# A change to a kernel

A Trainium2 kernel in raw Bass. Each change is traced through the code before it is run; then its result is given, and at the end why.

## The inputs

From the reference program:

~~~python
kernel_name = 'mk_xattn_ffn_d1_seqx_r4_6cc75c'
~~~

The reference program's inputs, by name, type and shape:

~~~text
x: float32 [4, 512, 512]
ctx_2048: float32 [4, 1601, 512]
L0_xattn_q_w: float32 [512, 512]
L0_xattn_q_b: float32 [512]
L0_xattn_k_w: float32 [512, 512]
L0_xattn_k_b: float32 [512]
L0_xattn_v_w: float32 [512, 512]
L0_xattn_v_b: float32 [512]
L0_xattn_k_img_w: float32 [512, 512]
L0_xattn_k_img_b: float32 [512]
L0_xattn_v_img_w: float32 [512, 512]
L0_xattn_v_img_b: float32 [512]
L0_xattn_o_w: float32 [512, 512]
L0_xattn_o_b: float32 [512]
L0_xattn_norm_q_w: float32 [512]
L0_xattn_norm_k_w: float32 [512]
L0_xattn_norm_k_img_w: float32 [512]
L0_ffn_router_w: float32 [32, 512]
L0_ffn_e_bias: float32 [32]
L0_ffn_W_gate: float32 [32, 512, 256]
L0_ffn_W_up: float32 [32, 512, 256]
L0_ffn_W_down: float32 [32, 256, 512]
L0_ffn_shared_gate: float32 [512, 512]
L0_ffn_shared_up: float32 [512, 512]
L0_ffn_shared_down: float32 [512, 512]
~~~

## The kernel

This version passes the check below. Parts that the changes do not touch are left out, as marked.

~~~python
from contextlib import ExitStack
import numpy as np
import concourse.bass as bass
from concourse import mybir
ALU = mybir.AluOpType
ACT = mybir.ActivationFunctionType
F32 = mybir.dt.float32
F16 = mybir.dt.float16
U32 = mybir.dt.uint32
P = 128
BASE = 16512
B, L, D = 4, 512, 512
T = B * L
NC = D // P
HEADS, HD = 16, 32
NG = HEADS // 4
# ... lines 17 to 22 left out
QT = L // P
# ... lines 24 to 42 left out
E, TOPK, CAP, I = 32, 4, 80, 256
GRP, TOPG = 8, 3
NT = T // P
I2 = 512
NI = I2 // P
TROW = D + E
DUMMY = P
# ... lines 50 to 54 left out
SG, SU, SD = range(3)
# ... lines 56 to 73 left out
        self.ident = at("ident", 202 * KB_, [P, P], F16)
# ... lines 75 to 84 left out
        self.swt = [self.sg, self.su, self.sd]
# ... lines 86 to 88 left out
        self.x1s = [at(f"x1s{i}", o * KB_, [P, 4, D], F32) for i, o in enumerate((74, 82, 90, 100))]
        self.hs = at("hs", 182 * KB_, [P, 2, NI, D], F16)
# ... lines 91 to 105 left out
        self.before = at("before", 73 * KB_ + 512, [P, P], F16)
# ... lines 107 to 124 left out
def attention_program(nc, m, d, x1_dram, x2_dram, table, out):
    with ExitStack() as ctx:
        def event(name):
            return ctx.enter_context(nc.semaphore(name))
        wts, keys, vals, quer, attn, nums, work = (
            m.wts, m.keys, m.vals, m.quer, m.attn, m.nums, m.work)
        sel, mxrow, vec, raw, hl0, rcp, ident = (
# ... lines 132 to 134 left out
        swt, sstage, x2t = m.swt, m.sstage, m.x2t
        ps = ctx.enter_context(nc.psum_tensor("ps", [P, 8, 512], F32))
# ... lines 137 to 146 left out
        xs = [halves(11), halves(19)]
# ... lines 148 to 165 left out
        st6, mv, rs, rs2 = small[:, 6:12], small[:, 12:14], small[:, 14:15], small[:, 15:16]
# ... lines 167 to 173 left out
        NUM, DEN, TURN, XTURN = 6, 7, 4, 5
# ... lines 175 to 199 left out
        n_norm, n_hi, n_lo, n_turn, n_out = (event("n_norm"), event("n_hi"), event("n_lo"), event("n_turn"),
                                             event("n_out"))
        s_tab, s_x2 = [event("s_tab0"), event("s_tab1")], [event("s_x20"), event("s_x21")]
# ... lines 203 to 208 left out
        def upto(eng, sem, n):
            if n > 0:
                eng.wait_ge(sem, n)
# ... lines 212 to 234 left out
        def _(sp):
# ... lines 236 to 241 left out
            def load_x(bb, b):
                sp.dma_start(xraw, d["x"][b * L:(b + 1) * L, :].rearrange("(j p) n -> p j n", p=P)).then_inc(s_x, 16)
# ... lines 244 to 248 left out
            def residual(q, b, j):
                if j >= 2:
                    sp.wait_ge(n_norm, xn(q, j - 2))
                upto(sp, s_st[j % 2], 16 * ((q * QT + j) // 2))
                sp.dma_start(xres[j % 2], d["x"][b * L + j * P:b * L + (j + 1) * P, :]).then_inc(s_xres[j % 2], 16)
            def store(q, b, j):
                sp.wait_ge(o_out, xn(q, j))
                sp.dma_start(x1_dram[b * L + j * P:b * L + (j + 1) * P, :], xres[j % 2]).then_inc(s_st[j % 2], 16)
            def store_norm(q, b, j):
                sp.wait_ge(n_norm, xn(q, j))
                sp.dma_start(table[b * L + j * P:b * L + (j + 1) * P, 0:D], xn2[j % 2]).then_inc(s_tab[j % 2], 16)
            def store_turned(q, b, j):
                sp.wait_ge(n_out, xn(q, j))
                sp.dma_start(x2_dram[b * L + j * P:b * L + (j + 1) * P, :], x2st[j % 2]).then_inc(s_x2[j % 2], 16)
            def load_turned(b):
                sp.dma_start(x2t[b][:, :, :, :, :].rearrange("p j a c k -> p j (a c k)"),
                             x2_dram[b * L:(b + 1) * L, :].rearrange("(j p) n -> p j n", p=P)).then_inc(s_xt, 16)
            def one_pass(p):
# ... lines 267 to 278 left out
                for bb, b in passes(p):
# ... lines 280 to 283 left out
                    for i in range(SLOTS):
# ... lines 285 to 296 left out
                        if bb == 0 and i == 6:
                            sp.wait_ge(s_z0, 2)
                            zero = mxrow[:, :, :].rearrange("p g q -> p (g q)").bitcast(F32)
                            sp.dma_start(table[T:T + DUMMY, :], zero[:, 0:TROW]).then_inc(s_zero, 16)
# ... lines 301 to 324 left out
                for j in range(2):
                    for sem in (s_st, s_tab, s_x2):
# ... lines 327 to 338 left out
        def _(pool):
            pool.memset(ident[:, :], 0.0).then_inc(s_i0, 1)
# ... lines 341 to 346 left out
            def key_scale(bb, i):
                pool.wait_ge(k_sq, slot(bb, i))
                pool.tensor_scalar(rtmp, ssq[i % 2], 1.0 / D, 1e-6, ALU.mult, ALU.add).then_inc(k_var, 1)
# ... lines 350 to 352 left out
            def x_scale(bb, j):
                pool.wait_ge(x_mv, xn(bb, j))
                pool.tensor_scalar(rs2, mv[:, 1:2], 1.0, 1e-5, ALU.mult, ALU.add).then_inc(x_var, 1)
                pool.wait_ge(x_var, xn(bb, j))
                pool.tensor_tensor(rs, rs2, mhalf, ALU.pow).then_inc(x_rs, 1)
            def out_scale(q, j):
                pool.wait_ge(n_mv, xn(q, j))
                pool.tensor_scalar(rs2n, mvn[j % 2][:, 1:2], 1.0, 1e-5, ALU.mult, ALU.add).then_inc(n_var, 1)
# ... lines 361 to 384 left out
        def _(act):
# ... lines 386 to 388 left out
            def ctx_high(bb, k):
                act.wait_ge(s_raw[k % 2], 16 * loads(bb, k))
                upto(act, v_mm, kvn(bb, k) - 3 if k >= 3 else 0)
                act.copy(hl[k % 3][:, 0, :], raw[:, k % 2, :]).then_inc(c_hi, 1)
# ... lines 393 to 399 left out
            def key_high(bb, i):
                act.wait_ge(k_norm, slot(bb, i))
                upto(act, k_turn, slot(bb, i) - 2 if i >= 2 else 0)
                act.copy(stack[i % 2][:, 0, :], kraw[i % 2]).then_inc(k_hi, 1)
# ... lines 404 to 407 left out
            def x_high(bb, j):
                act.wait_ge(x_norm, xn(bb, j))
                upto(act, x_turn, xn(bb, j) - 2 if j >= 2 else 0)
                act.copy(xs[j % 2][:, 0, :], xnorm).then_inc(x_hi, 1)
            def x_store(bb, j):
                act.wait_ge(x_turn, xn(bb, j))
                act.copy(xt[:, j, :], xturned).then_inc(x_out, 1)
            def out_high(q, g):
                act.wait_ge(a_at, gn(q, g))
                act.copy(attn[:, g, 0, :], nums[:, g, 0, :]).then_inc(a_hi, 1)
            def norm_high(q, j):
                act.wait_ge(n_norm, xn(q, j))
                upto(act, n_turn, xn(q, j) - 2)
                act.copy(xs2[j % 2][:, 0, :], xn2[j % 2]).then_inc(n_hi, 1)
            def norm_store(q, j):
                act.wait_ge(n_turn, xn(q, j))
                upto(act, s_x2[j % 2], 16 * ((q * QT + j) // 2))
                act.copy(x2st[j % 2], ps[:, 7 - j % 2, :].bitcast(F16)).then_inc(n_out, 1)
# ... lines 426 to 460 left out
            def exponentials(bb, b):
                if b > 0:
                    for j in range(2):
                        for sem in (s_st, s_tab, s_x2):
# ... lines 465 to 497 left out
        def _(dve):
            def weight_low(p, w):
                dve.wait_ge(w_hi, 6 * p + W_ORDER.index(w) + 1)
                dve.scalar_tensor_tensor(wts[:, w, 1, :], wstage[w], WS, wts[:, w, 0, :], ALU.mult,
                                         ALU.subtract).then_inc(w_lo, 1)
            def ctx_low(bb, k):
                dve.wait_ge(c_hi, kvn(bb, k))
                dve.tensor_tensor(hl[k % 3][:, 1, :], raw[:, k % 2, :], hl[k % 3][:, 0, :],
                                  ALU.subtract).then_inc(c_lo, 1)
# ... lines 507 to 534 left out
            def key_low(bb, i):
                dve.wait_ge(k_hi, slot(bb, i))
                dve.tensor_tensor(stack[i % 2][:, 1, :], kraw[i % 2], stack[i % 2][:, 0, :],
                                  ALU.subtract).then_inc(k_lo, 1)
# ... lines 539 to 547 left out
            def x_stats(bb, j):
# ... lines 549 to 552 left out
                dve.bn_aggr(mv, st6).then_inc(x_mv, 1)
            def x_normed(bb, j):
                dve.wait_ge(x_rs, xn(bb, j))
                dve.tensor_scalar(xnorm, xraw[:, j, :], mv[:, 0:1], rs, ALU.subtract, ALU.mult).then_inc(x_norm, 1)
            def x_low(bb, j):
                dve.wait_ge(x_hi, xn(bb, j))
                dve.tensor_tensor(xs[j % 2][:, 1, :], xnorm, xs[j % 2][:, 0, :], ALU.subtract).then_inc(x_lo, 1)
            def weigh(q, g):
                dve.wait_ge(a_sel, gn(q, g))
                dve.tensor_tensor(nums[:, g, 1, :], nums[:, g, 1, :], ps[:, NUM, :], ALU.mult).then_inc(a_mi, 1)
                dve.tensor_tensor(nums[:, g, 0, :], nums[:, g, 0, :], ps[:, DEN, :], ALU.mult).then_inc(a_mt, 1)
# ... lines 564 to 567 left out
            def out_low(q, g):
                dve.wait_ge(a_hi, gn(q, g))
                dve.tensor_tensor(attn[:, g, 1, :], nums[:, g, 0, :], attn[:, g, 0, :], ALU.subtract).then_inc(a_lo, 1)
# ... lines 571 to 580 left out
            def out_norm(q, j):
                dve.wait_ge(n_rs, xn(q, j))
                upto(dve, s_tab[j % 2], 16 * ((q * QT + j) // 2))
                dve.tensor_scalar(xn2[j % 2], xres[j % 2], mvn[j % 2][:, 0:1], rsn[j % 2], ALU.subtract,
                                  ALU.mult).then_inc(n_norm, 1)
            def norm_low(q, j):
                dve.wait_ge(n_hi, xn(q, j))
                dve.tensor_tensor(xs2[j % 2][:, 1, :], xn2[j % 2], xs2[j % 2][:, 0, :], ALU.subtract).then_inc(n_lo, 1)
            def ffn_weight(p, i):
                dve.wait_ge(s_fw[i], 16 * (p + 1))
                dve.tensor_scalar(swt[i][:, 0, :], sstage[i][:, :], WS, None, ALU.mult).then_inc(f_whi, 1)
                dve.wait_ge(f_whi, 3 * p + i + 1)
                dve.scalar_tensor_tensor(swt[i][:, 1, :], sstage[i][:, :], WS, swt[i][:, 0, :], ALU.mult,
                                         ALU.subtract).then_inc(f_wlo, 1)
# ... lines 595 to 683 left out
            def maxima(bb):
# ... lines 685 to 698 left out
                for g in range(NG):
                    dve.tensor_scalar(mh[:, g, :, :, 0:2], mx[:, g, :, :, :].rearrange("p h t s -> p t h s"),
                                      -1.0 / SHIFT, None, ALU.mult).then_inc(m_neg, 1)
                dve.wait_ge(m_turn, bb - B + 1)
                dve.tensor_copy(mxrow[:, :, :].rearrange("p g q -> p (g q)"),
                                ps[:, 0:2, :].rearrange("p a n -> p (a n)").bitcast(F16)).then_inc(m_row, 1)
# ... lines 705 to 731 left out
            dve.tensor_scalar(chk[:, 1, :], chk[:, 1, :], 1.0 / SAFE, ODD, ALU.is_lt, ALU.mult).then_inc(f_chk, 1)
# ... lines 733 to 742 left out
        def _(pe):
            PARTS = ((0, 0), (0, 1), (1, 0))
            def product(out, lhs, w, cols=slice(0, P)):
                steps = [(c, a, z) for c in range(NC) for a, z in PARTS]
                for k, (c, a, z) in enumerate(steps):
                    mm = pe.matmul(out, lhs(a, c)[:, cols], wts[:, w, z, c * D:(c + 1) * D],
                                   start=(k == 0), stop=(k == len(steps) - 1))
                return mm
            def mixed(bank, lhs, wt, wi):
                steps = [(c, a, z) for c in range(NC) for a, z in PARTS]
                for k, (c, a, z) in enumerate(steps):
                    for lo, hi, w in ((0, SPLIT, wt), (SPLIT, P, wi)):
                        mm = pe.matmul(ps[lo:hi, bank, :], lhs(a, c)[:, lo:hi], wts[:, w, z, c * D:(c + 1) * D],
# ... lines 756 to 759 left out
            def key(bb, i):
# ... lines 761 to 767 left out
                if i in Q_AT:
# ... lines 769 to 772 left out
                    product(ps[:, bank, :], lambda a, c: xt[:, j, a * D + c * P:a * D + (c + 1) * P], WQ).then_inc(k_mm, 1)
# ... lines 774 to 780 left out
                else:
                    product(ps[:, bank, :], ctx_lhs(k), WK if k > 2 else WKI).then_inc(k_mm, 1)
            def value(bb, k):
# ... lines 784 to 790 left out
                else:
                    if bb % B == 0 and k == 0:
                        pe.wait_ge(w_lo, 6 * (bb // B) + 2)
                    product(ps[:, bank, :], ctx_lhs(k), WV if k > 2 else WVI).then_inc(v_mm, 1)
# ... lines 795 to 802 left out
            def turn_x(bb, j):
# ... lines 804 to 806 left out
                for a in range(2):
                    for c in range(NC):
                        tr = pe.transpose(xturned[:, (a * NC + c) * P:(a * NC + c + 1) * P],
                                          xs[j % 2][:, a, c * P:(c + 1) * P], ident[:, :])
                tr.then_inc(x_turn, 1)
            def spread(bb, q, g):
# ... lines 813 to 817 left out
                for t, bank in ((1, NUM), (0, DEN)):
                    mm = pe.matmul(ps[:, bank, :], sel[:, g, t, :], rcp[:, :], start=True, stop=True)
                mm.then_inc(a_sel, 1)
            def output(q, j):
# ... lines 822 to 829 left out
                if j == 3:
                    pe.wait_ge(n_out, xn(q, 0))
                product(ps[:, 6 + j % 2, :], lambda a, c: attn[:, c, a, j * P:(j + 1) * P], WO).then_inc(o_mm, 1)
            def turn_out(q, j):
                pe.wait_ge(n_lo, xn(q, j))
                if j < 3:
                    pe.wait_ge(o_out, xn(q, j + 1))
                else:
                    pe.wait_ge(n_out, xn(q, 1))
                bank = ps[:, 7 - j % 2, :].bitcast(F16)
                for a in range(2):
                    for c in range(NC):
                        tr = pe.transpose(bank[:, (a * NC + c) * P:(a * NC + c + 1) * P],
                                          xs2[j % 2][:, a, c * P:(c + 1) * P], ident[:, :])
                tr.then_inc(n_turn, 1)
# ... lines 845 to 864 left out
            def score_maxima(bb):
# ... lines 866 to 869 left out
                if bb % B > 0:
                    pe.wait_ge(o_out, xn(out_batch(bb - 1), QT - 1))
                    pe.wait_ge(n_out, xn(out_batch(bb - 1), QT - 1))
                for g in range(NG):
                    for h in range(4):
                        for t in range(QT):
                            k = (g * 4 + h) * QT + t
                            bank = 4 * (k % 2)
                            upto(pe, m_max, n0 + k - 1 if k >= 2 else 0)
                            for c, (a, z) in enumerate(((0, 512), (512, 1024), (1024, TXT), (TXT, TXT + IMG))):
                                for e, (ka, qa) in enumerate(PARTS):
                                    mm = pe.matmul(ps[:, bank + c, 0:z - a],
                                                   quer[h * HD:(h + 1) * HD, g, qa, t * P:(t + 1) * P],
                                                   keys[h * HD:(h + 1) * HD, g, ka, a:z], start=(e == 0), stop=(e == 2))
                            mm.then_inc(m_sc, 1)
                pe.wait_ge(m_neg, (bb - B + 1) * (1 + NG))
                row = ps[:, 0:2, :].rearrange("p a n -> p (a n)").bitcast(F16)
                for g in range(NG):
                    for t in range(QT):
                        at = (g * QT + t) * P
                        tr = pe.transpose(row[:, at:at + P], mh[:, g, t, :, :].rearrange("p h r -> p (h r)"), ident[:, :])
                tr.then_inc(m_turn, 1)
                pe.wait_ge(m_row, bb - B + 1)
            def attention(bb, b, p):
                def scores(s):
# ... lines 895 to 904 left out
                    terms = [(keys[:, g, ka, t * P:(t + 1) * P], quer[:, g, qa, :]) for ka, qa in PARTS]
                    if p == 1:
                        terms.append((mark[:, 0 if n > 2 else 2 if n == 2 else 1, :], mxrow[:, g, :]))
                    for e, (k, q) in enumerate(terms):
                        for h in range(4):
                            pair = (2 * s + h // 2) % 3
                            mm = pe.matmul(ps[:, 2 * pair + h % 2, :], k[h * HD:(h + 1) * HD, :],
                                           q[h * HD:(h + 1) * HD, :], start=(e == 0), stop=(e == len(terms) - 1))
                    mm.then_inc(a_sc, 1)
                def numerator(s, a, z, first, last):
                    g, n = s // KT, s % KT
                    for h in range(4):
                        mm = pe.matmul(ps[h * HD:(h + 1) * HD, NUM, :],
                                       vals[a:z, ORDER[n], g * P + h * HD:g * P + (h + 1) * HD],
                                       prob[a:z, s % PROBS, h, :], start=first, stop=last)
                    return mm
                def denominator(g, kind, src, rows, a=0, z=L, first=False, last=False):
                    for h in range(4):
                        mm = pe.matmul(ps[h * HD:(h + 1) * HD, DEN, a:z], ones[0:rows, kind, g, :],
                                       src[0:rows, h, a:z], start=first, stop=last)
                    return mm
                def weighted(s):
                    g, n = s // KT, s % KT
                    pe.wait_ge(a_exp, unit(bb, 2 * s + 1))
                    if n == 0:
                        if g == 0:
                            if b > 0:
                                pe.wait_ge(o_out, xn(out_batch(bb - 1), QT - 1))
                                pe.wait_ge(n_out, xn(out_batch(bb - 1), QT - 1))
# ... lines 934 to 947 left out
                    else:
                        numerator(s, 0, P, False, n == KT - 1).then_inc(a_av, 1)
                        if g > 0 and n in (6, 8):
                            if n == 6:
                                pe.wait_ge(a_sum, added(bb, g - 1, ADDS - 1))
                            at = 0 if n == 6 else L // 2
                            mm = denominator(g - 1, 0, sums[(g - 1) % 2], P, at, at + L // 2)
                            if n == 8:
                                mm.then_inc(a_den, 1)
# ... lines 957 to 1001 left out
def ffn_program(nc, m, d, x1_dram, x2_dram, table, out):
    with ExitStack() as ctx:
        def event(name):
            return ctx.enter_context(nc.semaphore("f_" + name))
        wts, vec, nums, attn, sel, rcp, ident, small = m.wts, m.vec, m.nums, m.attn, m.sel, m.rcp, m.ident, m.small
        swt, x2t, x1s, hs, oneh, ioS, rt, gt = m.swt, m.x2t, m.x1s, m.hs, m.oneh, m.ioS, m.rt, m.gt
        ex, rc, m16, c16, pv16, rwt, rraw, gidx, top8 = (
            m.ex, m.rc, m.m16, m.c16, m.pv16, m.rwt, m.rraw, m.gidx, m.top8)
        identf, before, ones16, io32, ebias, ia, ib, idx = (
            m.identf, m.before, m.ones16, m.io32, m.ebias, m.ia, m.ib, m.idx)
# ... lines 1012 to 1014 left out
        ps = ctx.enter_context(nc.psum_tensor("f_ps", [P, 8, 512], F32))
        mhalf, vbias = small[:, 16:17], small[:, 20:24]
# ... lines 1017 to 1029 stand in the diff
        s_sc = event("s_sc")
        s_const, s_i0 = event("s_const"), event("s_i0")
        r_lo = event("r_lo")
        t_sel, t_mt, t_at, t_hi, t_lo = (event(n) for n in ("t_sel", "t_mt", "t_at", "t_hi", "t_lo"))
        t_bias, t_mm, t_out = event("t_bias"), event("t_mm"), event("t_out")
        n_mv, n_var, n_rs = event("n_mv"), event("n_var"), event("n_rs")
        n_norm, n_hi, n_lo, n_turn, n_out = (event(n) for n in ("n_norm", "n_hi", "n_lo", "n_turn", "n_out"))
# ... lines 1037 to 1040 left out
        f_gu, f_e, f_t, f_h, f_hi, f_lo = (event(n) for n in ("f_gu", "f_e", "f_t", "f_h", "f_hi", "f_lo"))
        f_dn, f_ac = event("f_dn"), event("f_ac")
# ... lines 1043 to 1045 left out
        def upto(eng, sem, n):
            if n > 0:
                eng.wait_ge(sem, n)
# ... lines 1049 to 1056 left out
        def _(sp):
            for e, ahead in ((m_xc, 1), (m_w, 1), (m_t, 1), (m_h, 2), (m_ht, 1), (m_hc, 1), (m_y, 2), (m_yf, 2)):
                sp.sem_inc(e, ahead)
            sp.dma_start(x1t[:, :, :], d["x"][(B - 1) * L:B * L, :].rearrange("(j p) n -> p j n", p=P)).then_inc(s_xr, 16)
            sp.dma_start(rraw[:, :], d["rw"]).then_inc(s_r, 16)
# ... lines 1062 to 1077 stand in the diff
                    sp.wait_ge(f_ac, j + 1)
                    sp.dma_start(out[j * P:(j + 1) * P, :], x1s[k][:, q, :]).then_inc(s_o, 16)
            results(0)
            sp.wait_ge(e_wv, 1)
            sp.dma_start(table[0:T, D:TROW].rearrange("(j p) n -> p j n", p=P), rt[5][:, :, :]).then_inc(s_wt, 16)
# ... lines 1083 to 1091 left out
            sp.wait_ge(s_o, 16 * NT)
            sp.wait_ge(s_sc, 16 * E)
        @block.gpsimd
        def _(pool):
# ... lines 1096 to 1108 left out
            for j in range(QT):
                pool.tensor_tensor(x1t[:, j, :], x1t[:, j, :], vec[:, OB, :], ALU.add).then_inc(t_bias, 1)
            for j in range(QT):
                pool.wait_ge(n_mv, j + 1)
                upto(pool, n_rs, j)
# ... lines 1114 to 1126 stand in the diff
                i = (n - 1) % RING
                pool.indirect_dma_start(out=xg[i][:, :], out_offset=None, in_=table[:, :],
                                        in_offset=bass.IndirectOffsetOnAxis(ap=idx[:, n - 1:n], axis=0)).then_inc(
# ... lines 1130 to 1136 left out
            pool.wait_ge(s_o, 16 * NT)
# ... lines 1138 to 1146 left out
        def _(act):
            def out_high(g):
                act.wait_ge(t_at, g + 1)
                act.copy(attn[:, g, 0, :], nums[:, g, 0, :]).then_inc(t_hi, 1)
            def gate_tanh(n):
                act.wait_ge(f_gu, n + 1)
                upto(act, f_t, n)
                act.activation(ex[:, :], ps[:, n % 2, :], ACT.Tanh, scale=0.5 / WS).then_inc(f_e, 1)
            def gate_high(n):
                act.wait_ge(f_h, n + 1)
                if n % NI == 0:
                    upto(act, f_dn, n)
# ... lines 1159 to 1166 stand in the diff
                         ps[:, TURN_BANK[j], :].bitcast(F16)).then_inc(n_out, 1)
            for g in range(NG):
                out_high(g)
# ... lines 1170 to 1176 left out
            norm_high(3)
            norm_store(2)
            norm_store(3)
# ... lines 1180 to 1186 stand in the diff
            for k in range(CAP * E // 512):
# ... lines 1188 to 1194 stand in the diff
                act.wait_ge(m_gu, n)
                act.wait_ge(m_t, n)
                act.activation(eg[:, :], ps[0:CAP, 7 if u % 2 == 0 else 0, 0:I], ACT.Tanh, scale=0.5).then_inc(m_e, 1)
# ... lines 1198 to 1210 left out
        def _(dve):
# ... lines 1212 to 1216 left out
            TT = dve.tensor_tensor
            def weigh(g):
# ... lines 1219 to 1221 left out
                TT(nums[:, g, 1, :], nums[:, g, 1, :], ps[:, image, :], ALU.mult).then_inc(link, 1)
                TT(nums[:, g, 0, :], nums[:, g, 0, :], ps[:, text, :], ALU.mult).then_inc(t_mt, 1)
# ... lines 1224 to 1227 left out
            def out_low(g):
                dve.wait_ge(t_hi, g + 1)
                TT(attn[:, g, 1, :], nums[:, g, 0, :], attn[:, g, 0, :], ALU.subtract).then_inc(t_lo, 1)
            def out_rows(j):
                dve.wait_ge(t_mm, j + 1)
                dve.wait_ge(t_bias, j + 1)
                dve.scalar_tensor_tensor(x1t[:, j, :], ps[:, OUT_BANK[j], :], 1.0 / WS, x1t[:, j, :], ALU.mult,
                                         ALU.add).then_inc(t_out, 1)
                dve.wait_ge(t_out, j + 1)
                chain(dve.bn_stats(st6, x1t[:, j, :]))
# ... lines 1238 to 1249 stand in the diff
                dve.scalar_tensor_tensor(rc[:, :], ex[:, :], 1.0, ps[:, n % 2, :], ALU.add, ALU.mult).then_inc(f_t, 1)
                dve.wait_ge(f_t, n + 1)
                dve.scalar_tensor_tensor(rc[:, :], rc[:, :], 0.5 / WS / WS, ps[:, 2 + n % 2, :], ALU.mult,
                                         ALU.mult).then_inc(f_h, 1)
            def gate_low(n):
                dve.wait_ge(f_hi, n + 1)
                TT(hs[:, 1, n % NI, :], rc[:, :], hs[:, 0, n % NI, :], ALU.subtract).then_inc(f_lo, 1)
            def residual(bk):
                dve.wait_ge(s_xl, 16 * min(bk + 1, B - 1))
                for q in range(4):
                    dve.wait_ge(f_dn, bk * 4 + q + 1)
                    xq = x1s[bk][:, q, :]
                    dve.scalar_tensor_tensor(xq, ps[:, 4 + q % 2, :], 1.0 / WS, xq, ALU.mult, ALU.add).then_inc(f_ac, 1)
            dve.memset(ia[:, :], 0.0).then_inc(s_const, 1)
            weigh(0)
# ... lines 1265 to 1270 left out
            chain(dve.tensor_scalar(rwt[:, 0, :], rraw[:, :], WS, None, ALU.mult))
            dve.scalar_tensor_tensor(rwt[:, 1, :], rraw[:, :], WS, rwt[:, 0, :], ALU.mult, ALU.subtract).then_inc(r_lo, 1)
# ... lines 1273 to 1276 left out
            gate(0)
            norm_low(0)
            gate_low(0)
# ... lines 1280 to 1294 left out
            chain(TT(sc[:, :, :], scores[:, :, :], ebias[:, :].unsqueeze(1).to_broadcast([P, NT, E]), ALU.add))
            q4 = sc[:, :, :].rearrange("p j (g k) -> p (j g) k", k=4)
            G = [fl(t) for t in gt]
            chain(TT(G[0], q4[:, :, 0], q4[:, :, 1], ALU.max))
            gate(1)
            chain(TT(G[1], q4[:, :, 0], q4[:, :, 1], ALU.min))
            gate_low(1)
            chain(TT(G[2], q4[:, :, 2], q4[:, :, 3], ALU.max))
            chain(TT(G[3], q4[:, :, 2], q4[:, :, 3], ALU.min))
            chain(TT(G[4], G[0], G[2], ALU.max))
            gate(2)
            chain(TT(G[5], G[0], G[2], ALU.min))
            gate_low(2)
            chain(TT(G[0], G[1], G[3], ALU.max))
            chain(TT(G[1], G[5], G[0], ALU.max))
            chain(TT(G[2], G[4], G[1], ALU.add))
            def top(values):
                for j in range(NT):
                    ins = dve.max(top8[:, j, :], values[:, j, :])
                chain(ins)
            def top_index(values):
                for j in range(NT):
                    ins = dve.max_index(gidx[:, j, :], top8[:, j, :], values[:, j, :])
                chain(ins)
            def is_rank(dst, r, iota, n):
                chain(TT(dst[:, :, :], gt[5][:, :, r:r + 1].to_broadcast([P, NT, n]),
                         iota[:, :].unsqueeze(1).to_broadcast([P, NT, n]), ALU.is_equal))
            gate(3)
            top(gt[2])
            gate_low(3)
            top_index(gt[2])
            chain(dve.tensor_copy(gt[5][:, :, :], gidx[:, :, :]))
            is_rank(gt[0], 0, io8, GRP)
            is_rank(gt[1], 1, io8, GRP)
# ... lines 1329 to 1361 stand in the diff
            chain(dve.tensor_scalar(wsum[:, :], wsum[:, :], 1e-20, None, ALU.add))
            chain(dve.reciprocal(wsum[:, :], wsum[:, :]))
# ... lines 1364 to 1369 stand in the diff
            chain(dve.tensor_scalar(fl(pv16), fl(masked), BIG, None, ALU.add))
            def one_hot(j):
                if j >= 2:
# ... lines 1373 to 1416 stand in the diff
                dve.tensor_copy(xgt[u % 2][:, :, :].rearrange("p c s -> p (c s)"), ps[:, 6, 0:NC * CAP]).then_inc(m_xc, 1)
                dve.wait_ge(s_g[u], count)
                if not isinstance(n, int) or n > RING:
                    dve.wait_ge(m_yf, n - RING + 2)
                dve.tensor_copy(wc[u][:, :], xg[u][:, bass.ds(n - 1 + D, 1)]).then_inc(m_w, 1)
            def hidden(n, u):
# ... lines 1423 to 1425 left out
                dve.scalar_tensor_tensor(hh[:, :], eg[:, :], 1.0, gu[:, 0:I], ALU.add, ALU.mult).then_inc(m_t, 1)
                dve.wait_ge(m_t, n + 1)
                dve.scalar_tensor_tensor(hh[:, :], hh[:, :], 0.5, gu[:, I:2 * I], ALU.mult, ALU.mult).then_inc(m_h, 1)
# ... lines 1429 to 1442 left out
        def _(pe):
            PARTS = ((0, 0), (0, 1), (1, 0))
            def product(out_, lhs, rhs, chunks):
                steps = [(c, a, z) for c in range(chunks) for a, z in PARTS]
                for k, (c, a, z) in enumerate(steps):
                    mm = pe.matmul(out_, lhs(a, c), rhs(z, c), start=(k == 0), stop=(k == len(steps) - 1))
                return mm
# ... lines 1450 to 1453 left out
            def output(j):
                if j == 0:
                    pe.wait_ge(t_lo, NG)
                if j == 3:
                    pe.wait_ge(t_out, 1)
                product(ps[:, OUT_BANK[j], :], lambda a, c: attn[:, c, a, j * P:(j + 1) * P],
                        lambda z, c: wts[:, WO, z, c * D:(c + 1) * D], NC).then_inc(t_mm, 1)
            def turn_out(j):
                pe.wait_ge(n_lo, j + 1)
                if j < 3:
                    pe.wait_ge(t_out, j + 2)
                else:
                    pe.wait_ge(n_out, 1)
                bank = ps[:, TURN_BANK[j], :].bitcast(F16)
# ... lines 1468 to 1474 stand in the diff
                    pe.wait_ge(n_out, j - LB + 1)
                return product(ps[:, ROUTER, j * E:(j + 1) * E], lambda a, c: x2t[j // QT][:, j % QT, a, c, :],
                               lambda z, c: rwt[:, z, c * E:(c + 1) * E], NC)
            def gate_up(n):
                bk, it = n // NI, n % NI
                upto(pe, f_h, n - 1)
                for w, bank in ((SG, n % 2), (SU, 2 + n % 2)):
# ... lines 1482 to 1496 stand in the diff
                for k in range(CAP * E // 512):
                    row, bank = slot_row(k)
                    mm = pe.matmul(ps[row:row + 1, bank, :], tok[:, j:j + 1], flat[:, k * 512:(k + 1) * 512],
                                   start=(j == 0), stop=(j == NT - 1))
                mm.then_inc(e_a2, 1)
# ... lines 1502 to 1504 left out
            gate_up(0)
# ... lines 1506 to 1513 left out
            pe.wait_ge(s_x2, 16)
            for j in range(2 * QT, 3 * QT):
                route(j)
            turn_out(2)
            turn_out(3)
# ... lines 1519 to 1558 stand in the diff
                for c in range(NC):
                    tr = pe.transpose(ps[:, 6, c * CAP:(c + 1) * CAP], xg[u][:, c * P:(c + 1) * P], identf[0:CAP, 0:CAP])
                tr.then_inc(m_xt, 1)
            def gate_up_rows(n, u, count):
# ... lines 1563 to 1565 left out
                for c in range(NC):
                    mm = pe.matmul(ps[0:CAP, 7 if u % 2 == 0 else 0, :], xgt[u % 2][:, c, :], wring[:, u, c * 512:(c + 1) * 512],
                                   start=(c == 0), stop=(c == NC - 1))
                mm.then_inc(m_gu, 1)
# ... lines 1570 to 1575 left out
            def down_rows(n, u):
                pe.wait_ge(m_hc, n + 1)
                pe.wait_ge(m_yf, n)
                for c in range(2):
# ... lines 1580 to 1586 stand in the diff
            gate_up_rows(1, 0, 16)
            def experts(o, last):
                for k in range(RING):
# ... lines 1590 to 1599 left out
def lay_ffn(inputs):
    f = {k[len("L0_ffn_"):]: np.asarray(v) for k, v in inputs.items() if k.startswith("L0_ffn_")}
    def chunks(w):
        k, n = w.shape
        return w.reshape(k // P, P, n).transpose(1, 0, 2).reshape(P, -1)
    w3 = np.stack([chunks(f["shared_gate"].T), chunks(f["shared_up"].T), chunks(f["shared_down"].T)])
    gu = np.concatenate([f["W_gate"], f["W_up"]], axis=2).reshape(E, NC, P, 2 * I).transpose(0, 2, 1, 3).reshape(E, P, -1)
    dn = f["W_down"].reshape(E, 2, P, D).transpose(0, 2, 1, 3).reshape(E, P, -1)
    return {"rw": chunks(f["router_w"].T), "ebias": f["e_bias"], "w3": w3, "wx": np.concatenate([gu, dn], axis=2)}
def build(nc, d, out):
    x1_dram = nc.dram_tensor("x1", (T, D), F32).ap()
    x2_dram = nc.dram_tensor("x2t_rows", (T, 2 * D), F16).ap()
    table = nc.dram_tensor("table", (T + DUMMY, TROW), F32).ap()
    m = Memory(nc)
    attention_program(nc, m, d, x1_dram, x2_dram, table, out)
    ffn_program(nc, m, d, x1_dram, x2_dram, table, out)
def kernel(**inputs):
# ... lines 1617 to 1626 left out
    return result[:T].reshape(B, L, D)
~~~

## The check

Each version is built for the chip and then run in the instruction-level simulator with its race detector on. The run must end, and the outputs must be finite and agree with the reference within bounds. A version can fail by a data race, a semaphore race, a deadlock, NaN or inf, wrong values, a read of memory that it has not written, or a refusal by the build. The simulator fills memory that was never written with NaN and refuses most reads of bytes that still belong to an earlier tile.

## Change 1, to the kernel above

~~~diff
--- before.py
+++ after.py
@@ -1017,13 +1017,13 @@
         st6, mv, var, rs = small[:, 25:31], [small[:, 32 + 2 * j:34 + 2 * j] for j in range(QT)], small[:, 44:45], \
             [small[:, 40 + j:41 + j] for j in range(QT)]
         spare = nums[:, :, :, :].rearrange("p g s q -> p (g s) q")
-        xn = [spare[:, j, :] for j in range(2)]
-        xs = [spare[:, 2 + j, :].bitcast(F16).rearrange("p (s n) -> p s n", s=2) for j in range(2)]
+        xn = [spare[:, j, :] for j in range(QT)]
+        xs = [spare[:, QT + j, :].bitcast(F16).rearrange("p (s n) -> p s n", s=2) for j in range(QT)]
         x1t = x1s[B - 1]
         LB = (B - 1) * QT
         s_r, s_xr = event("s_r"), event("s_xr")
         s_xl = event("s_xl")
-        s_x2, s_tab = event("s_x2"), [event("s_tab0"), event("s_tab1")]
+        s_x2, s_tab = event("s_x2"), event("s_tab")
         s_o, s_ia, s_wt = event("s_o"), event("s_ia"), event("s_wt")
         s_ring = [event(f"s_ring{i}") for i in range(RING)]
         s_g = [event(f"s_g{i}") for i in range(RING)]
@@ -1062,16 +1062,16 @@
             sp.dma_start(ebias[:, :], d["ebias"].partition_broadcast(P)).then_inc(s_r, 16)
             sp.dma_start(x2t[2][:, :, :, :, :].rearrange("p j a c k -> p j (a c k)"),
                          x2_dram[2 * L:3 * L, :].rearrange("(j p) n -> p j n", p=P)).then_inc(s_x2, 16)
-            for k in range(B - 1):
-                sp.dma_start(x1s[k][:, :, :], x1_dram[k * L:(k + 1) * L, :].rearrange("(j p) n -> p j n", p=P)).then_inc(
-                    s_xl, 16)
             for e in range(RING - 1):
                 sp.dma_start(wring[:, e, :], d["wx"][e]).then_inc(s_ring[e], 16)
             sp.wait_ge(t_sel, NG)
             sp.dma_start(wring[:, RING - 1, :], d["wx"][RING - 1]).then_inc(s_ring[RING - 1], 16)
             for j in range(QT):
                 sp.wait_ge(n_norm, j + 1)
-                sp.dma_start(table[(LB + j) * P:(LB + j + 1) * P, 0:D], xn[j % 2]).then_inc(s_tab[j % 2], 16)
+                sp.dma_start(table[(LB + j) * P:(LB + j + 1) * P, 0:D], xn[j]).then_inc(s_tab, 16)
+            for k in range(B - 1):
+                sp.dma_start(x1s[k][:, :, :], x1_dram[k * L:(k + 1) * L, :].rearrange("(j p) n -> p j n", p=P)).then_inc(
+                    s_xl, 16)
             def results(k):
                 for q in range(QT):
                     j = k * QT + q
@@ -1114,13 +1114,12 @@
                 pool.tensor_scalar(var, mv[j][:, 1:2], 1.0, 1e-5, ALU.mult, ALU.add).then_inc(n_var, 1)
                 pool.wait_ge(n_var, j + 1)
                 pool.tensor_tensor(rs[j], var, mhalf, ALU.pow).then_inc(n_rs, 1)
-            pool.wait_ge(t_lo, NG)
+            pool.wait_ge(n_turn, QT)
             pool.iota(ioS[:, :, :], [[1, CAP], [0, E]], base=0, channel_multiplier=0, allow_small_or_imprecise_dtypes=True).then_inc(c, 1)
             pool.iota(tok[:, :], [[P, NT]], base=-T, channel_multiplier=1, allow_small_or_imprecise_dtypes=True).then_inc(c, 1)
             pool.iota(sio[:, :], [[1, 1]], base=0, channel_multiplier=1, allow_small_or_imprecise_dtypes=True).then_inc(c, 1)
             pool.wait_ge(e_idx, 1)
-            for j in range(2):
-                pool.wait_ge(s_tab[j], 32)
+            pool.wait_ge(s_tab, 16 * QT)
             pool.wait_ge(s_wt, 16)
             pool.wait_ge(f_gu, 2 * NI)
             def gather(n):
@@ -1159,8 +1158,7 @@
                 act.copy(hs[:, 0, n % NI, :], rc[:, :]).then_inc(f_hi, 1)
             def norm_high(j):
                 act.wait_ge(n_norm, j + 1)
-                upto(act, n_turn, j - 1)
-                act.copy(xs[j % 2][:, 0, :], xn[j % 2]).then_inc(n_hi, 1)
+                act.copy(xs[j][:, 0, :], xn[j]).then_inc(n_hi, 1)
             def norm_store(j):
                 act.wait_ge(n_turn, j + 1)
                 act.copy(x2t[B - 1][:, j, :, :, :].rearrange("p a c k -> p (a c k)"),
@@ -1180,7 +1178,7 @@
             act.wait_ge(e_r, 1)
             act.activation(rt[0][:, :, :].rearrange("p j e -> p (j e)"), ps[:, ROUTER, :], ACT.Exp,
                            scale=-1.0 / WS).then_inc(e_ez, 1)
-            for n in range(1, 14):
+            for n in range(1, 15):
                 gate_tanh(n)
                 gate_high(n)
             act.wait_ge(e_a2, NT)
@@ -1188,7 +1186,7 @@
                 row, bank = slot_row(k)
                 cp = act.copy(arow_sb[:, k * 512:(k + 1) * 512], ps[row:row + 1, bank, :])
             cp.then_inc(e_ar, 1)
-            for n in range(14, 4 * NI):
+            for n in range(15, 4 * NI):
                 gate_tanh(n)
                 gate_high(n)
             def expert(n, u):
@@ -1238,12 +1236,10 @@
                 dve.bn_aggr(mv[j], st6).then_inc(n_mv, 1)
             def out_norm(j):
                 dve.wait_ge(n_rs, j + 1)
-                if j >= 2:
-                    dve.wait_ge(s_tab[j % 2], 16)
-                dve.tensor_scalar(xn[j % 2], x1t[:, j, :], mv[j][:, 0:1], rs[j], ALU.subtract, ALU.mult).then_inc(n_norm, 1)
+                dve.tensor_scalar(xn[j], x1t[:, j, :], mv[j][:, 0:1], rs[j], ALU.subtract, ALU.mult).then_inc(n_norm, 1)
             def norm_low(j):
                 dve.wait_ge(n_hi, j + 1)
-                TT(xs[j % 2][:, 1, :], xn[j % 2], xs[j % 2][:, 0, :], ALU.subtract).then_inc(n_lo, 1)
+                TT(xs[j][:, 1, :], xn[j], xs[j][:, 0, :], ALU.subtract).then_inc(n_lo, 1)
             def gate(n):
                 dve.wait_ge(f_e, n + 1)
                 upto(dve, f_lo, n)
@@ -1329,33 +1325,33 @@
             chain(TT(gt[0][:, :, :], gt[0][:, :, :], gt[1][:, :, :], ALU.add))
             is_rank(gt[1], 2, io8, GRP)
             chain(TT(gt[0][:, :, :], gt[0][:, :, :], gt[1][:, :, :], ALU.add))
+            gate(4)
             residual(0)
+            gate_low(4)
             chain(TT(masked[:, :, :].rearrange("p j (g k) -> p (j g) k", k=4), q4,
                      G[0].unsqueeze(2).to_broadcast([P, NT * GRP, 4]), ALU.mult))
             chain(dve.tensor_scalar(fl(masked), fl(masked), 0.0, None, ALU.add))
-            gate(4)
+            gate(5)
             top(masked)
-            gate_low(4)
+            gate_low(5)
             top_index(masked)
-            gate(5)
+            gate(6)
             chain(dve.tensor_copy(gt[5][:, :, :], gidx[:, :, :]))
             is_rank(mask, 0, io32, E)
-            gate_low(5)
+            gate_low(6)
             is_rank(tmp, 1, io32, E)
             chain(TT(mask[:, :, :], mask[:, :, :], tmp[:, :, :], ALU.add))
             is_rank(tmp, 2, io32, E)
-            gate(6)
+            gate(7)
             chain(TT(mask[:, :, :], mask[:, :, :], tmp[:, :, :], ALU.add))
             is_rank(tmp, 3, io32, E)
-            gate_low(6)
+            gate_low(7)
             chain(TT(mask[:, :, :], mask[:, :, :], tmp[:, :, :], ALU.add))
             chain(dve.tensor_copy(fl(m16), fl(mask)))
             for j in range(1, NT):
                 chain(TT(c16[:, j, :], c16[:, j - 1, :], m16[:, j - 1, :], ALU.add))
                 if j == 5:
-                    gate(7)
-                if j == 10:
-                    gate_low(7)
+                    gate(8)
             dve.sem_inc(e_m16, 1)
             chain(TT(fl(tmp), fl(scores), fl(mask), ALU.mult))
             chain(dve.tensor_reduce(wsum[:, :], tmp[:, :, :], mybir.AxisListType.X, ALU.add))
@@ -1364,6 +1360,7 @@
             chain(dve.scalar_tensor_tensor(wv[:, :, :], tmp[:, :, :], RSCALE, wsum[:, :].unsqueeze(2).to_broadcast([P, NT, E]),
                                            ALU.mult, ALU.mult))
             residual(1)
+            gate_low(8)
             dve.wait_ge(e_pos, 1)
             chain(dve.scalar_tensor_tensor(fl(tmp), ps[:, POSITION, :], float(CAP), fl(mask), ALU.is_lt, ALU.mult))
             chain(dve.scalar_tensor_tensor(fl(masked), ps[:, POSITION, :], -BIG, fl(tmp), ALU.add, ALU.mult))
@@ -1373,44 +1370,36 @@
                     dve.wait_ge(e_a2, j - 1)
                 TT(oneh[:, j % 2, :, :], ioS[:, :, :], pv16[:, j, :].unsqueeze(1).to_broadcast([P, CAP, E]),
                    ALU.is_equal).then_inc(e_oh, 1)
-            for j in range(2):
-                dve.wait_ge(s_tab[j], 32)
+            dve.wait_ge(s_tab, 16 * QT)
             one_hot(0)
             one_hot(1)
             chain(TT(fl(wv), fl(wv), fl(tmp), ALU.mult))
             dve.sem_inc(e_wv, 1)
-            gate(8)
-            gate_low(8)
-            for j in (2, 3, 4):
-                one_hot(j)
-            gate(9)
-            gate_low(9)
-            for j in (5, 6, 7):
-                one_hot(j)
-            gate(10)
-            gate_low(10)
-            for j in (8, 9, 10):
-                one_hot(j)
-            gate(11)
-            gate_low(11)
-            for j in (11, 12):
-                one_hot(j)
+            for n in range(9, 13):
+                gate(n)
+                if n < 12:
+                    gate_low(n)
+                one_hot(2 * (n - 8))
+                one_hot(2 * (n - 8) + 1)
             residual(2)
-            for j in (13, 14, 15):
-                one_hot(j)
-            gate(12)
             gate_low(12)
+            one_hot(10)
+            one_hot(11)
             gate(13)
             gate_low(13)
+            for j in (12, 13):
+                one_hot(j)
+            gate(14)
+            gate_low(14)
+            for j in (14, 15):
+                one_hot(j)
+            gate(15)
+            gate_low(15)
             dve.wait_ge(s_ia, 16)
             chain(dve.tensor_scalar(ib[:, :], ia[:, :], 0.0, None, ALU.is_equal))
             chain(dve.tensor_scalar(ib[:, :], ib[:, :], sio[0:CAP, 0:1], None, ALU.mult))
             chain(dve.scalar_tensor_tensor(ib[:, :], ia[:, :], float(T), ib[:, :], ALU.add, ALU.add))
             dve.tensor_copy(idx[:, :], ib[:, :]).then_inc(e_idx, 1)
-            gate(14)
-            gate_low(14)
-            gate(15)
-            gate_low(15)
             residual(3)
             def rows(n, u, count):
                 dve.wait_ge(m_xt, n)
@@ -1468,7 +1457,7 @@
                 for a in range(2):
                     for c in range(NC):
                         tr = pe.transpose(bank[:, (a * NC + c) * P:(a * NC + c + 1) * P],
-                                          xs[j % 2][:, a, c * P:(c + 1) * P], ident[:, :])
+                                          xs[j][:, a, c * P:(c + 1) * P], ident[:, :])
                 tr.then_inc(n_turn, 1)
             def route(j):
                 if j >= LB:
@@ -1482,15 +1471,27 @@
                     mm = product(ps[:, bank, :], lambda a, c: swt[w][:, a, c * D + it * P:c * D + (it + 1) * P],
                                  lambda z, c: x2t[bk][:, :, z, c, :], NC)
                 mm.then_inc(f_gu, 1)
-            def down(bk):
+            def down_part(bk, q, chunks):
+                for c in chunks:
+                    for a, z in PARTS:
+                        mm = pe.matmul(ps[:, 4 + q % 2, :], hs[:, a, c, q * P:(q + 1) * P],
+                                       swt[SD][:, z, c * D:(c + 1) * D], start=(c == 0 and (a, z) == PARTS[0]),
+                                       stop=(c == NI - 1 and (a, z) == PARTS[-1]))
+                return mm
+            def down_first(bk):
+                pe.wait_ge(f_lo, bk * NI + NI - 1)
+                if bk == 0:
+                    pe.wait_ge(n_out, QT)
+                for q in range(2):
+                    upto(pe, f_ac, bk * 4 + q - 1)
+                    down_part(bk, q, range(NI - 1))
                 pe.wait_ge(f_lo, bk * NI + NI)
-                for q in range(4):
-                    n = bk * 4 + q + 1
-                    upto(pe, f_ac, n - 2)
-                    if n <= 2:
-                        pe.wait_ge(n_out, QT)
-                    product(ps[:, 4 + q % 2, :], lambda a, c: hs[:, a, c, q * P:(q + 1) * P],
-                            lambda z, c: swt[SD][:, z, c * D:(c + 1) * D], NI).then_inc(f_dn, 1)
+                for q in range(2):
+                    down_part(bk, q, (NI - 1,)).then_inc(f_dn, 1)
+            def down_last(bk):
+                for q in range(2, 4):
+                    pe.wait_ge(f_ac, bk * 4 + q - 1)
+                    down_part(bk, q, range(NI)).then_inc(f_dn, 1)
             def slots_of(j):
                 pe.wait_ge(e_oh, j + 1)
                 flat = oneh[:, j % 2, :, :].rearrange("p s e -> p (s e)")
@@ -1519,40 +1520,39 @@
             for j in range(3 * QT, NT):
                 rt_last = route(j)
             rt_last.then_inc(e_r, 1)
-            for n in range(1, 4):
+            for n in range(1, 5):
                 gate_up(n)
-            down(0)
-            for n in range(4, 8):
+            down_first(0)
+            down_last(0)
+            for n in range(5, 9):
                 gate_up(n)
-            down(1)
+            down_first(1)
+            down_last(1)
             pe.wait_ge(s_const, N_CONST)
             pe.wait_ge(e_m16, 1)
             flat = lambda t: t[:, :, :].rearrange("p j e -> p (j e)")
             pe.wait_ge(e_ez, 1)
             pe.matmul(ps[:, POSITION, :], before[:, :], flat(m16), start=True, stop=False)
             pe.matmul(ps[:, POSITION, :], ones16[:, :], flat(c16), start=False, stop=True).then_inc(e_pos, 1)
-            gate_up(8)
-            slots_of(0)
-            slots_of(1)
-            gate_up(9)
-            for j in (2, 3, 4):
-                slots_of(j)
-            gate_up(10)
-            for j in (5, 6, 7):
-                slots_of(j)
-            gate_up(11)
-            for j in (8, 9, 10):
-                slots_of(j)
-            gate_up(12)
-            down(2)
-            for j in (11, 12):
-                slots_of(j)
+            for n in range(9, 13):
+                gate_up(n)
+                slots_of(2 * (n - 9))
+                slots_of(2 * (n - 9) + 1)
+            down_first(2)
+            slots_of(8)
+            slots_of(9)
+            down_last(2)
+            slots_of(10)
+            slots_of(11)
             gate_up(13)
-            for j in (13, 14, 15):
-                slots_of(j)
+            slots_of(12)
+            slots_of(13)
             gate_up(14)
+            slots_of(14)
+            slots_of(15)
             gate_up(15)
-            down(3)
+            down_first(3)
+            down_last(3)
             def turn_rows(n, u, count):
                 pe.wait_ge(s_g[u], count)
                 pe.wait_ge(m_xc, n)
@@ -1580,7 +1580,6 @@
                     mm = pe.matmul(ps[0:CAP, 2 + u % 2, :], ht[u % 2][:, c, :], wring[:, u, 2048 + c * D:2048 + (c + 1) * D],
                                    start=(c == 0), stop=(c == 1))
                 mm.then_inc(m_y, 1)
-            pe.wait_ge(f_ac, NT)
             pe.wait_ge(e_ar, 1)
             turn_rows(1, 0, 16)
             turn_rows(2, 1, 16)
~~~

### Trace

**Step 1. Hunks in order.**
- `xn` grows to rows 0..3 of `spare`, `xs` moves to rows 4..7, and `s_tab` becomes one semaphore.
- SP: the three `x1s` loads move behind the table stores.
- Pool: the wait before the `ioS`, `tok`, `sio` iotas changes from `t_lo` to `n_turn, QT`; one `s_tab` wait replaces two.
- ACT: `norm_high` drops its `n_turn` wait; the copy of the slot rows sits after gate 14 instead of 13.
- DVE: `out_norm` drops its `s_tab` wait; gates, residuals and one-hots are reordered, and `e_idx` now follows `gate_low(15)`.
- PE: `turn_out` reads `xs[j]`; `down` is split into `down_first` and `down_last` (banks 4, 5); the order of products changes; `f_ac, NT` before `turn_rows` is removed.

**Step 2. Shapes and first writes of the normalisation rows.** `nums[:, g, s, :]` gives 4 x 2 = 8 rows of 512 fp32. `xs[3]` is row 7, in bounds; 512 fp32 viewed as F16 is 1024 elements, which `s=2` splits into 2 x 512. Could `out_norm(0)` overwrite `nums` still read by `out_low`? `out_rows(0)` waits `t_mm, 1`; PE's `output(0)` waits `t_lo, NG`, which follows all four `out_low` calls. ACT writes `xs[j]` only after `n_norm`. Both are ordered.

**Step 3. Removed waits.** `n_turn, j - 1` protected `xs[j % 2]` against reuse; each `xs[j]` is now written once. `s_tab[j % 2], 16` protected `xn[j % 2]`; each `xn[j]` is also written once. Bytes that later belong to another buffer need a different guard. Pool now waits for all four transposes (`n_turn, QT`) before its iotas. DVE has `dve.wait_ge(s_tab, 16 * QT)` before `one_hot(0)`, and `e_pos` places it behind PE's four `turn_out` calls. The address of `oneh` is left out, as are those of `ioS` and `rwt`, so their overlap with rows 4..7 cannot be settled from the print.

**Step 4. The merged `s_tab`.** Four DMAs add 16 each, total 64. Both waiters ask for 64, never for a partial count. The Trainium skill's DMA page warns that two DMAs in flight on one semaphore can satisfy an intermediate wait; 64 needs every completion, so this form is safe.

**Step 5. Moved `x1s` loads.** SP first reaches `n_norm, 4`, whose producers do not need `s_xl` in the printed lines. `residual(0)` waits 16, `residual(1)` 32, `residual(2)` 48, `residual(3)` 48. Waits of 16 and 32 are intermediate with three loads in flight, the case that same page warns about. Does the change create it? The three DMAs were back to back with those waits already; they are now issued later, with the same mutual order and counts. The exposure is inherited by a version that passed this check.

**Step 6. Pool's later iotas, cycle?** Pool finishes `n_rs` 4 before waiting for `n_turn` 4. `turn_out(3)` needs `n_lo` 4 and `n_out` 1, from DVE and ACT. PE waits `s_const, N_CONST` only after `down_last(1)`, and `one_hot(0)` follows `e_pos`. The DVE waits in lines 1280 to 1294 are unseen. No printed line closes a cycle.

**Step 7. First trips, block 0.** PE runs `gate_up(1..4)`. `gate_up(4)` waits `f_h` 3 and reuses banks 0 and 2, last read by gate 2: correct. DVE runs `gate(4)`, with `f_lo` 4 already posted, then `residual(0)`. `down_first(0)` waits `f_lo` 3, `n_out` 4, then `f_lo` 4, and posts `f_dn` 1, 2. `residual(0)` posts `f_ac` 1, 2. `down_last(0)` waits `f_ac` 1 and 2 and posts `f_dn` 3, 4. ACT's `gate_high(4)` waits `f_dn` 4 and then writes `hs` chunk 0; `gate_low(4)` stands after `residual(0)`. No cycle.

**Step 8. Block 1.** `gate(8)` at `j == 5` needs `f_gu` 9; PE has `gate_up(5..8)` before `down_first(1)`, and `f_lo` 8 came from `gate_low(7)`. `down_first(1)` waits `f_ac` 3 for bank 4 and 4 for bank 5, exactly the last readers of block 0. `gate_high(8)` waits `f_dn` 8; `residual(1)` precedes `gate_low(8)`. `rc` stays live across `tmp`, `wsum` and `wv` work. Could they share bytes? Before the change gate 8 wrote `rc` after `wv` was complete, so `wv` is not there; the other addresses are unseen.

**Step 9. Middle trip, gates 9..12.** DVE produces one-hots 2,3 / 4,5 / 6,7 / 8,9. PE consumes slots 0,1 / 2,3 / 4,5 / 6,7 after gate_ups 9..12. `one_hot(8)` waits `e_a2` 7, from `slots_of(6)`, whose `e_oh` 7 was posted in the previous trip. `one_hot(9)` waits 8: closed. `down_first(2)` waits `f_lo` 11, 12 and `f_ac` 7, 8, all earlier. Slots 8 and 9 need `e_oh` 9, 10, issued before `residual(2)`. `down_last(2)` then waits `f_ac` 9, 10. `gate_high(12)` gets `f_dn` 12, so `gate_low(12)` goes on.

**Step 10. Last trips.** `one_hot(10)` and `one_hot(11)` wait `e_a2` 9 and 10. PE runs slots 10, 11, then `gate_up(13)` with `f_h` 12. One-hots 12, 13 wait 11, 12; `gate_up(14)` needs `f_h` 13, satisfied by gate 12. One-hots 14, 15 wait 13, 14. ACT does gates 1..14, then `e_a2` 16, copies, and gate 15. DVE's `gate_low(14)` therefore does not wait behind `e_a2`, and `gate(15)` comes after one-hot 15. Moving only one side would have locked; both moved.

**Step 11. Open accumulation groups.** `down_first` leaves q=0 open in bank 4 and q=1 in bank 5. The first matmul alone has `start=True`; c=3 continues with `start=False`. The PSUM page of the Trainium skill says a start clears bits only in its own bank and quadrants, so the two groups do not disturb each other. No other product sits between the halves. MATMUL order on PE places earlier chunks before the one that carries `f_dn`.

**Step 12. Removed `f_ac, NT`.** PE may enter `turn_rows(1, 0, 16)` while DVE reads banks 4, 5 for `residual(3)`. It writes bank 6, and `e_ar` remains, behind all slot products, their ACT copies and the POSITION reads. `turn_rows(2)` waits `m_xc` 2: one is SP's head start, the other DVE's copy in `rows`, which follows `residual(3)`. The wait in `gate_up_rows` is left out; its `xgt` operand comes from that DVE copy.

**Step 13. Index path.** `s_ia` needs the slot rows from ACT. `gate(15)` depends on neither `s_ia` nor `e_idx`. `down_last(3)` waits `f_ac` 13, 14 from `residual(3)`, after `e_idx`; nothing printed makes `e_idx` need that product.

**Step 14. Weighing.** Every traced count meets and the gate, down and slot orders have no cycle. The riskiest new access is `xs` in rows 4..7 beside the iota buffers, closed by `pool.wait_ge(n_turn, QT)`; unseen aliases of those rows are the remaining doubt. The forecast is a pass.

Verdict before the run: it passes the check (chance of passing: 79 in 100).

### Result

The version failed with a semaphore race.

~~~text
SemaphoreRace: DVE (I-28448) waits for semaphore $193 f_s_xl >= 16, which can be met by SP (I-27604) (incremented it to 16) and also by SP (I-27606) (incremented it to 48): on hardware the wait may pass after either.
~~~

## Trying a fix

The message says that the DVE wait for `f_s_xl` 16, in `residual(0)`, can be met by the load SP I-27604 or by I-27606, whose increment brings 48. `16 * min(bk + 1, B - 1)` asks for 16, 32, 48, 48 while three loads share the semaphore and finish on several engines in no common order. Step 5 called this inherited. Before, the loads preceded the table stores, and `out_norm(2)` and `out_norm(3)` waited for such stores ahead of `residual(0)`; that likely ordered every `s_xl` increment before the wait. The change moved the loads behind the stores and dropped those DVE waits. A repair must leave no increment uncounted. Waiting for `16 * (B - 1)` does so for every residual, mends the 32 too, keeps the moved loads and needs no further semaphore.

~~~diff
--- before.py
+++ after.py
@@ -1252,5 +1252,5 @@
                 TT(hs[:, 1, n % NI, :], rc[:, :], hs[:, 0, n % NI, :], ALU.subtract).then_inc(f_lo, 1)
             def residual(bk):
-                dve.wait_ge(s_xl, 16 * min(bk + 1, B - 1))
+                dve.wait_ge(s_xl, 16 * (B - 1))
                 for q in range(4):
                     dve.wait_ge(f_dn, bk * 4 + q + 1)
~~~

Three loads add 48 in all, so no `s_xl` increment is left outside the wait, whichever load lands first. SP issues the loads after `n_norm` 4, which DVE posts before `residual(0)`, and no printed line makes them need a residual, so no deadlock is expected. The remaining risk is a second fault that this one hid: an alias of rows 4 to 7 of `spare`, or another order that rested on the dropped `s_tab` waits. Chance of passing: 80 in 100.

The patched version passed the check.

The run confirms that the full count removes the reported race with the later loads kept; the patched version was not run on a chip. "A repair must leave no increment uncounted" is too strict: an uncounted increment is also safe when ordered after the wait or after the counted increments. The patch cures the fault, but `residual(0)` gives up starting before the second and third loads land. That the dropped `s_tab` waits had ordered them was not tested alone.

## Why change 1 failed

For a wait for at least a count on a semaphore that DMA loads share, an increment that it does not count must be ordered after the wait or after the increments that it counted, unless increments ordered before the wait already meet the count. The loads have neither order. On the Trainium skill's DMA page, engine completions of a later DMA can fill an earlier one's count. The wait may then pass before `x1s[0]` has landed, and `residual(0)` would read stale rows, or the load would overwrite its sums. A chip is at risk too (not run).

The passing kernel was likely protected by more than early issue. SP issued the loads before the table stores, and `out_norm(2)` waited for `s_tab[0]` 16. By the same page a semaphore increment lands only after every earlier write from its engine, and both the 128-partition loads and stores use all 16 engines. The store's full count would then mean that the loads' increments had landed. The calls of `out_norm` stand in left-out lines, so their place ahead of `residual(0)` on DVE is inferred.

The trace in hindsight. Step 5 went wrong. It named the exact waits, cited the warning, and closed with "The exposure is inherited by a version that passed this check". Equal order and counts among the loads do not mean equal exposure: the loads had moved behind the table stores. Step 3 credited `s_tab[j % 2], 16` only with guarding `xn[j % 2]`, and did not ask what else had completed when that wait passed. Step 4 applied a sufficient test to `s_tab`, where 64 is the full sum; the same test on `s_xl` gives 16 of 48, and no other order was left to make that safe. Step 14 then ranked the `xs` rows as riskiest and left `s_xl` out. The gate, down and slot counts of steps 7 to 10 recount correctly from the printed lines.

To carry over. When a change moves a group of DMA loads that share one semaphore, or drops a wait on a DMA issued after them, check each wait on that semaphore against the sum of all increments that may be in flight. A partial count is safe only where every increment that it does not count is ordered after the wait or after the increments that it counted, or where increments ordered before the wait already meet the count, even if the same wait passed before.
